# A change to a kernel

A Trainium2 kernel in raw Bass. Each change is traced through the code before it is run; then its result is given, and at the end why.

## The inputs

From the reference program:

~~~python
kernel_name = 'mk_perceiver_d4_seqx_r4_54b6b7'
~~~

The reference program's inputs, by name, type and shape:

~~~text
x: float32 [1, 128, 256]
ctx_1024: float32 [1, 12544, 256]
_lenS2: int32 [1]
mask_1x1xSxS2_if1: int32 [1, 1, 128, 12544]
L0_xattn_Wq: float32 [256, 256]
L0_xattn_Wk: float32 [256, 256]
L0_xattn_Wv: float32 [256, 256]
L0_xattn_gru_wi: float32 [768, 256]
L0_xattn_gru_wh: float32 [768, 256]
L0_xattn_gru_bi: float32 [768]
L0_xattn_gru_bh: float32 [768]
L0_xattn_slot_norm_w: float32 [256]
L0_xattn_input_norm_w: float32 [256]
L0_attn_qK: float32 [256, 256]
L0_attn_qV: float32 [256, 256]
L0_attn_kK: float32 [256, 256]
L0_attn_kV: float32 [256, 256]
L0_attn_vK: float32 [256, 256]
L0_attn_vV: float32 [256, 256]
L0_attn_pK: float32 [256, 256]
L0_attn_pV: float32 [256, 256]
L0_attn_fK: float32 [1024, 256]
L0_attn_fV: float32 [1024, 256]
L0_ffn_w_gate: float32 [768, 256]
L0_ffn_w_up: float32 [768, 256]
L0_ffn_w_down: float32 [256, 768]
L1_xattn_W: float32 [256, 256]
L1_xattn_b: float32 [256]
L1_attn_Wqkv: float32 [768, 256]
L1_attn_bqkv: float32 [768]
L1_attn_Wo: float32 [256, 256]
L1_attn_bo: float32 [256]
L1_ffn_Wg: float32 [256, 16]
L1_ffn_w1: float32 [16, 256, 1024]
L1_ffn_w2: float32 [16, 1024, 256]
L2_xattn_w_q: float32 [256, 256]
L2_xattn_w_k: float32 [256, 256]
L2_xattn_w_v: float32 [256, 256]
L2_xattn_w_o: float32 [256, 256]
L2_attn_Wq: float32 [256, 256]
L2_attn_Wk: float32 [256, 256]
L2_attn_Wv: float32 [256, 256]
L2_attn_Wb: float32 [256, 4]
L2_attn_conv_w_q: float32 [256, 4]
L2_attn_conv_w_k: float32 [256, 4]
L2_attn_conv_w_v: float32 [256, 4]
L2_attn_fir_short_w: float32 [4, 64, 5]
L2_attn_fir_long_w: float32 [4, 64, 64]
L2_attn_mlp_w1: float32 [272, 256]
L2_attn_mlp_b1: float32 [256]
L2_attn_mlp_w2: float32 [256, 4]
L2_attn_mlp_b2: float32 [4]
L2_attn_logit_temp: float32 [1]
L2_attn_conv_res_logit: float32 [4]
L2_attn_rms_w: float32 [64]
L2_attn_Wo: float32 [256, 256]
L2_ffn_wqkv: float32 [2, 256, 1536]
L2_ffn_q_scale: float32 [2, 64]
L2_ffn_k_scale: float32 [2, 64]
L2_ffn_wo: float32 [2, 512, 256]
L2_ffn_ln_g: float32 [2, 256]
L2_ffn_ln_b: float32 [2, 256]
L2_ffn_w1: float32 [2, 256, 1364]
L2_ffn_b1: float32 [2, 1364]
L2_ffn_w2: float32 [2, 682, 256]
L2_ffn_b2: float32 [2, 256]
L3_attn_Wq: float32 [256, 1024]
L3_attn_bq: float32 [1024]
L3_attn_Wkv: float32 [256, 256]
L3_attn_bkv: float32 [256]
L3_attn_Wo: float32 [1024, 256]
L3_ffn_t_emb: float32 [4, 256]
L3_ffn_sw1: float32 [256, 512]
L3_ffn_sb1: float32 [512]
L3_ffn_sw3: float32 [256, 512]
L3_ffn_sb3: float32 [512]
L3_ffn_sw2: float32 [512, 256]
L3_ffn_sb2: float32 [256]
L3_ffn_w1: float32 [8, 256, 256]
L3_ffn_b1: float32 [8, 256]
L3_ffn_w2: float32 [8, 256, 256]
L3_ffn_b2: float32 [8, 256]
~~~

## The kernel

This version passes the check below. Parts that the changes do not touch are left out, as marked.

~~~python
import itertools
from contextlib import ExitStack
import numpy as np
import concourse.bass as bass
from concourse import mybir
ALU = mybir.AluOpType
ACT = mybir.ActivationFunctionType
F32 = mybir.dt.float32
BF16 = mybir.dt.bfloat16
I32 = mybir.dt.int32
X_AXIS = mybir.AxisListType.X
PSUM_BANK = 512
P = 128
D = 256
DC = D // P
CTX = 12544
TILE = 7
GROUP = TILE * P
GROUPS = CTX // GROUP
KEYS_A = PSUM_BANK
KEYS_B = GROUP - KEYS_A
# ... lines 22 to 28 stand in the diff
        self.mem = ExitStack()
        return self
    def sb(self, name, shape, dt=F32):
        return self.mem.enter_context(self.nc.sbuf_tensor(f"{self.name}_{name}", shape, dt))
    def psum(self, name, banks=1):
# ... lines 34 to 45 stand in the diff
    for name, n in spec:
        parts[name] = buf[:, at:at + n]
        at += n
    return parts
# ... lines 50 to 56 stand in the diff
    def parts(self, name):
        return parts_of(self.buf(name), HOMES[name][0])
    def beyond(self, name, n):
        spec, at = HOMES[name]
        end = at + sum(w for _, w in spec)
        assert end + n <= REGION
        return self.region[:, end:end + n]
    def fetch(self, eng, name):
        eng.dma_start(self.buf(name), self.T[f"w_{name}"]).then_inc(self.arrived[name], 16)
    def wait(self, eng, name):
        eng.wait_ge(self.arrived[name], 16)
def linked(eng, sem):
    count = [0]
    def link(ins):
        count[0] += 1
        ins.then_inc(sem, 1)
        eng.wait_ge(sem, count[0])
    return link
def await_count(eng, sem, count):
    if not (isinstance(count, int) and count <= 0):
        eng.wait_ge(sem, count)
def chunks(ap, n):
    return ap.rearrange("p (c n) -> p c n", n=n)
def spread(ap, n):
    return ap.unsqueeze(2).to_broadcast([ap.shape[0], ap.shape[1], n])
def repeat(ap, n):
    return ap.unsqueeze(1).to_broadcast([ap.shape[0], n, ap.shape[1]])
def product(pe, out, pairs):
    for i, (lhs, rhs) in enumerate(pairs):
        last = pe.matmul(out, lhs, rhs, start=i == 0, stop=i == len(pairs) - 1)
    return last
def transposes(pe, out, src, ident, n):
    for c in range(n):
        last = pe.transpose(out[:, c, :], src[:, c * P:(c + 1) * P], ident)
    return last
def norm_buffers(st, tag):
    return st.sb(f"{tag}_stats", [P, 6]), st.sb(f"{tag}_mv", [P, 4])
def norm_vector(dve, link, st, tag, x, out, bufs, eps=LN_EPS):
    stats, mv = bufs
    link(dve.bn_stats(stats[:, :], x))
    link(dve.bn_aggr(mv[:, 0:2], stats[:, :]))
    dve.tensor_scalar(mv[:, 2:3], mv[:, 1:2], eps, None, ALU.add).then_inc(st(f"{tag}_var"), 1)
    dve.wait_ge(st(f"{tag}_std"), 1)
    link(dve.reciprocal(mv[:, 2:3], mv[:, 3:4]))
    dve.tensor_scalar(out, x, mv[:, 0:1], mv[:, 2:3], ALU.subtract, ALU.mult).then_inc(st(f"{tag}_done"), 1)
    dve.wait_ge(st(f"{tag}_done"), 1)
def norm_scalar(act, st, tag, bufs):
    act.wait_ge(st(f"{tag}_var"), 1)
    act.activation(bufs[1][:, 3:4], bufs[1][:, 2:3], ACT.Sqrt).then_inc(st(f"{tag}_std"), 1)
def softmax_vector(dve, link, st, tag, src, e, small, scale, mask=None, meanwhile=None):
    heads, n = e.shape[1], e.shape[2]
    if mask is not None:
        link(dve.scalar_tensor_tensor(out=e, in0=src, scalar=scale, in1=repeat(mask, heads),
                                      op0=ALU.mult, op1=ALU.add))
        src = e
    link(dve.tensor_reduce(small[:, 0, :], src, X_AXIS, ALU.max))
    dve.tensor_tensor(e, src, spread(small[:, 0, :], n), ALU.subtract).then_inc(st(f"{tag}_shifted"), 1)
    if meanwhile:
        meanwhile()
    dve.wait_ge(st(f"{tag}_exp"), 1)
    link(dve.tensor_reduce(small[:, 1, :], e, X_AXIS, ALU.add))
    link(dve.reciprocal(small[:, 0, :], small[:, 1, :]))
    dve.tensor_tensor(e, e, spread(small[:, 0, :], n), ALU.mult).then_inc(st(f"{tag}_probs"), 1)
    dve.wait_ge(st(f"{tag}_probs"), 1)
def softmax_scalar(act, st, tag, e, scale):
    act.wait_ge(st(f"{tag}_shifted"), 1)
    act.activation(e, e, ACT.Exp, scale=scale).then_inc(st(f"{tag}_exp"), 1)
def residual_vector(dve, st, x, add, ready):
    dve.wait_ge(st(ready), 1)
    dve.tensor_tensor(x, x, add, ALU.add).then_inc(st("residual"), 1)
    dve.wait_ge(st("residual"), 1)
SLOT_SPEC = [("wq", DC * D), ("wk", DC * D), ("slot_w", D), ("in_w", DC)]
GATE_SPEC = [("wv", DC * D), ("wi", DC * 3 * D), ("wh", DC * 3 * D), ("bi", 3 * D), ("bh", 3 * D)]
SLOT_ITERS = 3
SLOT_EPS = 1e-6
# ... lines 132 to 136 left out
def stage_slots(nc, K, T):
    with Stage(nc, "slots") as st:
# ... lines 139 to 416 left out
def stage_pattention(nc, K, T):
    with Stage(nc, "patt") as st:
# ... lines 419 to 595 left out
def stage_quantised(nc, K, T):
    with Stage(nc, "quant") as st:
# ... lines 598 to 692 left out
    def __init__(self, st, K, T, scale, qT, pad=None, load_rows=False):
        self.load_rows = load_rows
        self.st, self.K, self.T, self.scale, self.qT, self.pad = st, K, T, scale, qT, pad
# ... lines 696 to 718 left out
        st, K = self.st, self.K
# ... lines 720 to 826 left out
def stage_padded_xattn(nc, K, T):
    with Stage(nc, "padded") as st:
# ... lines 829 to 878 left out
def stage_plain_xattn(nc, K, T):
    with Stage(nc, "plain") as st:
# ... lines 881 to 910 left out
def stage_folded_attention(nc, K, T):
    with Stage(nc, "folded") as st:
# ... lines 913 to 938 left out
        with nc.Block() as block:
# ... lines 940 to 954 left out
                act.wait_ge(st("sdpa_probsT_mm"), 1)
                act.copy(prT[:, 8:16], headsT[:, 8:16]).then_inc(st("sdpa_probsT"), 1)
            @block.gpsimd
            def _(pool):
                pool.wait_ge(st("folded_in"), 16)
                for p in range(SLOTS):
                    if p == SLOTS - 1:
                        pool.wait_ge(st("o2_in"), 16)
                    K.ring.fetch_w1(pool, p)
                    K.ring.fetch_w2(pool, p)
            @block.tensor
            def _(pe):
                pe.wait_ge(st("ln_done"), 1)
                transposes(pe, T_mm[:, 0], h, K.ident, DC).then_inc(st("hT_mm"), 1)
                K.weights.wait(pe, "fold")
                pe.wait_ge(st("hT"), 1)
                for lo, hi in ((0, 512), (512, 3 * D)):
                    last = product(pe, mm[:, lo:hi], [(hT[:, c], wqkv[:, c, lo:hi]) for c in range(DC)])
                last.then_inc(st("qkv_mm"), 1)
                pe.wait_ge(st("q"), 1)
                for a in range(2):
                    last = transposes(pe, T_mm[:, a], q[:, a], K.ident, DC)
                last.then_inc(st("qkT_mm"), 1)
                pe.wait_ge(st("kblk"), 1)
                for c in range(DC):
                    for j in range(2):
                        last = pe.matmul(heads[:, 8 * c + 4 * j:8 * c + 4 * j + 4, :], qT[:, c], kblk[:, c, 4 * j:4 * j + 4, :],
                                         start=True, stop=True)
                last.then_inc(st("sdpa_scores"), 1)
                probs_transposed(pe, st, "sdpa", headsT, pr, K.ident)
                pe.wait_ge(st("sdpa_probsT"), 2)
                for hd in range(HEADS16):
                    last = pe.matmul(o_mm[:, hd * HEAD16:(hd + 1) * HEAD16], prT[:, hd, :], q[:, 2, hd * HEAD16:(hd + 1) * HEAD16],
                                     start=True, stop=True)
                last.then_inc(st("o_mm"), 1)
                pe.wait_ge(st("o2_in"), 16)
                transposes(pe, oT_mm, o2, K.ident, DC).then_inc(st("oT_mm"), 1)
                pe.wait_ge(st("oT"), 1)
                product(pe, y_mm, [(oT[:, c], wo[:, c]) for c in range(DC)]).then_inc(st("y_mm"), 1)
            @block.vector
            def _(dve):
                link = linked(dve, st("vector_step"))
                norm_vector(dve, link, st, "ln", K.x, h[:, :], lnb)
                dve.wait_ge(st("hT_mm"), 1)
                dve.tensor_copy(hT[:, :], T_mm[:, 0]).then_inc(st("hT"), 1)
                K.weights.wait(dve, "fold")
                dve.wait_ge(st("qkv_mm"), 1)
                dve.tensor_tensor(qkv[:, :], mm[:, 0:3 * D], W["bqkv"], ALU.add).then_inc(st("qkv"), 1)
                dve.wait_ge(st("folded_in"), 16)
                dve.tensor_copy(q[:, :].rearrange("p a (h d) -> p h a d", d=HEAD16), folded[:, :]).then_inc(st("q"), 1)
                dve.wait_ge(st("qkT_mm"), 1)
                link(dve.tensor_copy(qT[:, :], T_mm[:, 0]))
                for c in range(DC):
                    last = dve.tensor_tensor(kblk[:, c], repeat(T_mm[:, 1, c], 8), spread(W["head_mask"], P), ALU.mult)
                last.then_inc(st("kblk"), 1)
                dve.wait_ge(st("sdpa_scores"), 1)
                softmax_vector(dve, link, st, "sdpa", heads, pr[:, :], small[:, :, :], 1.0)
                dve.wait_ge(st("sdpa_probsT_mm"), 1)
                dve.tensor_copy(prT[:, 0:8], headsT[:, 0:8]).then_inc(st("sdpa_probsT"), 1)
                dve.wait_ge(st("o_mm"), 1)
                dve.tensor_copy(o[:, :], o_mm).then_inc(st("o"), 1)
                dve.wait_ge(st("oT_mm"), 1)
                dve.tensor_copy(oT[:, :], oT_mm).then_inc(st("oT"), 1)
                link(dve.tensor_tensor(K.x, K.x, W["bo"], ALU.add))
                residual_vector(dve, st, K.x, y_mm, "y_mm")
EXPERTS, PLACES, WIDE = 16, P // 16, 1024
FC = WIDE // P
MOE_SPEC = [("wg", DC * EXPERTS), ("places", PLACES)]
COUPLES = EXPERTS // 2
SLOTS = 4
SLOT_W1, SLOT_W2 = 2 * DC * WIDE, 2 * FC * D
QUARTERS, QUARTER = 4, 32
class ExpertRing:
    def __init__(self, nc, T, w1, w2, spare):
        self.T = T
        first, second = (buf.rearrange("p (a c n) -> p a c n", a=2, n=n) for buf, n in
# ... lines 1031 to 1038 stand in the diff
        for a in range(2):
            eng.dma_start(self.w1[p % SLOTS][:, a], self.T["moe_w1"][2 * p + a].rearrange("(c p) f -> p c f", p=P)).then_inc(self.w1_in[self.turn(p)[0]], 16)
    def fetch_w2(self, eng, p):
        for a in range(2):
            eng.dma_start(self.w2[p % SLOTS][:, a], self.T["moe_w2"][2 * p + a].rearrange("(c p) f -> p c f", p=P)).then_inc(self.w2_in[self.turn(p)[0]], 16)
    def wait_w1(self, eng, p):
        eng.wait_ge(self.w1_in[self.turn(p)[0]], 32 * self.turn(p)[1])
    def wait_w2(self, eng, p):
        eng.wait_ge(self.w2_in[self.turn(p)[0]], 32 * self.turn(p)[1])
def stage_experts(nc, K, T):
    with Stage(nc, "moe") as st:
        W = K.weights.parts("moe")
        wg = chunks(W["wg"], EXPERTS)
        w1, w2 = K.ring.w1, K.ring.w2
        h = st.sb("h", [P, D])
        hT = st.sb("hT", [P, DC, P])
        g = st.sb("g", [P, EXPERTS])
        best = st.sb("best", [P, EXPERTS])
        seen = st.sb("seen", [P, EXPERTS])
        zero = st.sb("zero", [P, EXPERTS])
        small = st.sb("small", [P, 8])
        here = st.sb("here", [P, PLACES])
        send = st.sb("send", [P, EXPERTS, QUARTERS, QUARTER])
        back = st.sb("back", [P, EXPERTS, P])
        mine = st.sb("mine", [P, DC, EXPERTS, QUARTER])
        hidden = st.sb("hidden", [P, 2, PSUM_BANK])
        hiddenT = st.sb("hiddenT", [P, 2, FC // 2, QUARTERS, QUARTER])
        result = st.sb("result", [P, 2, 2 * D])
        lnb = norm_buffers(st, "ln")
        mm = st.psum("mm", 1)
        mmT = mm[:, 0:D].rearrange("p (c k) -> p c k", k=P)
        gate_mm, before_mm = mm[:, D:D + EXPERTS], mm[:, D + EXPERTS:D + 2 * EXPERTS]
        wide = st.psum("wide", 4)
        hid = [wide[:, n * PSUM_BANK:(n + 1) * PSUM_BANK] for n in range(2)]
        res = [wide[:, n * PSUM_BANK:(n + 1) * PSUM_BANK] for n in (2, 3)]
        turned = st.psum("turned", 1)
        y_mm = st.psum("y", 1)[:, 0:D]
        with nc.Block() as block:
            @block.sync
            def _(sp):
                for p in range(SLOTS, COUPLES):
                    sp.wait_ge(st("hid_mm"), p - SLOTS + 1)
                    K.ring.fetch_w1(sp, p)
                    sp.wait_ge(st("res_mm"), p - SLOTS + 1)
                    K.ring.fetch_w2(sp, p)
                K.weights.fetch(sp, "cross")
            @block.gpsimd
            def _(pool):
                pool.memset(send[:, :], 0.0).then_inc(st("blank"), 1)
                pool.memset(mine[:, :], 0.0).then_inc(st("blank"), 1)
            @block.scalar
            def _(act):
                norm_scalar(act, st, "ln", lnb)
                act.wait_ge(st("shifted"), 1)
                act.activation(g[:, :], g[:, :], ACT.Exp, accum_out=small[:, 1:2]).then_inc(st("exp"), 1)
                act.wait_ge(st("sent_mm"), 1)
                act.copy(back[:, :], wide[:, :].rearrange("p (e k) -> p e k", k=P)).then_inc(st("back"), 1)
                for p in range(COUPLES):
                    act.wait_ge(st("turned_mm"), p + 1)
                    if p >= 2:
                        act.wait_ge(st("res_mm"), p - 1)
                    act.copy(hiddenT[:, p % 2].rearrange("p k a s -> p (k a s)"), turned[:, :]).then_inc(st("hiddenT"), 1)
            @block.tensor
            def _(pe):
                pe.wait_ge(st("ln_done"), 1)
                transposes(pe, mmT, h, K.ident, DC).then_inc(st("hT_mm"), 1)
                K.weights.wait(pe, "moe")
                pe.wait_ge(st("hT"), 1)
                product(pe, gate_mm, [(hT[:, c], wg[:, c]) for c in range(DC)]).then_inc(st("gate_mm"), 1)
                pe.wait_ge(st("best"), 1)
                pe.matmul(before_mm, K.before, best[:, :], start=True, stop=True).then_inc(st("before_mm"), 1)
                pe.wait_ge(st("send"), 1)
                for c in range(DC):
                    last = pe.matmul(mmT[:, c], h[:, c * P:(c + 1) * P], send[:, :, 0, 0:PLACES], start=True, stop=True)
                last.then_inc(st("mine_mm"), 1)
# ... lines 1114 to 1116 left out
                pe.wait_ge(st("mine"), 1)
                pe.wait_ge(st("back"), 1)
                def hide(p):
# ... lines 1120 to 1122 left out
                    for c in range(DC):
                        for j in range(QUARTERS):
                            a, half = j // 2, j % 2
                            last = pe.matmul(hid[p % 2][QUARTER * j:QUARTER * (j + 1), :], mine[:, c, 2 * p + a],
                                             w1[p % SLOTS][:, a, c, half * PSUM_BANK:(half + 1) * PSUM_BANK], start=c == 0, stop=c == DC - 1)
# ... lines 1128 to 1135 left out
                def narrow(p):
# ... lines 1137 to 1140 left out
                    for a in range(2):
                        for half in range(2):
                            for k in range(QUARTERS):
                                last = pe.matmul(res[p % 2][QUARTER * k:QUARTER * (k + 1), a * D:(a + 1) * D], hiddenT[:, p % 2, k, 2 * a + half],
                                                 w2[p % SLOTS][:, a, half * (FC // 2) + k], start=half == 0, stop=half == 1)
# ... lines 1146 to 1162 left out
            def _(dve):
# ... lines 1164 to 1189 left out
                dve.tensor_copy(mine[:, :, :, 0:PLACES], mmT.rearrange("p c (e s) -> p c e s", s=PLACES)).then_inc(st("mine"), 1)
# ... lines 1191 to 1213 left out
COLS = 32
# ... lines 1215 to 1219 left out
class Ring:
    def __init__(self, st):
# ... lines 1222 to 1225 left out
        for u in range(STEPS + 2):
            if u == 0:
                for p in range(VALUE_PIECES):
                    self.add(("values", 0, p), "act")
# ... lines 1230 to 1236 left out
    def projected_in(self, u):
# ... lines 1238 to 1240 left out
        kind, p = ("keys", "values")[s // 2], 2 * (s % 2)
# ... lines 1242 to 1261 left out
def stage_cross_heads(nc, K, T):
    with Stage(nc, "cross") as st:
# ... lines 1264 to 1269 left out
        values = st.sb("values", [P, 2, TILE, HEADS16, COLS])
# ... lines 1271 to 1302 left out
        def stored_values(item):
            _, g, p = item
            n = min(2, TILE - 2 * p)
            return (bank(item)[:, 0:n * D].rearrange("p (t h d) -> p t h d", t=n, d=HEAD16),
                    values[:, g % 2, 2 * p:2 * p + n, :, 0:HEAD16])
        def masked_before(u, half, j):
            return 2 * SETS * u + SETS * half + j
        with nc.Block() as block:
            @block.sync
            def _(sp):
                K.weights.fetch(sp, "delta")
                for g in range(GROUPS):
                    if g >= 2:
                        ring.await_filled(sp, ("values", g - 2, VALUE_PIECES - 1))
# ... lines 1317 to 1321 left out
            def _(pool):
                for b in range(2):
                    pool.memset(values[:, b, :, :, HEAD16 + 1:], 0.0).then_inc(st("ones"), 1)
                    pool.memset(values[:, b, :, :, HEAD16:HEAD16 + 1], 1.0).then_inc(st("ones"), 1)
# ... lines 1326 to 1331 left out
            def _(pe):
# ... lines 1333 to 1371 left out
                def attend(u):
# ... lines 1373 to 1375 left out
                    if s == 0:
                        for p in range(VALUE_PIECES):
                            ring.await_item(pe, ("values", g, p))
                        if g:
                            pe.wait_ge(st("added"), g)
                    for t in range(TILE):
                        for j in range(SETS):
                            last = pe.matmul(attended[COLS * j:COLS * (j + 1), s * P:(s + 1) * P], values[:, g % 2, t, set_head(s, j)],
# ... lines 1384 to 1397 left out
                for u in range(STEPS + 2):
                    if u < STEPS:
                        score(u, 0)
                    if u == 0:
                        for p in range(VALUE_PIECES):
                            project(("values", 0, p))
# ... lines 1404 to 1424 left out
            def _(act):
# ... lines 1426 to 1445 left out
                for u in range(STEPS + 2):
                    if u == 0:
                        act.wait_ge(st("ones"), 4)
                        for p in range(VALUE_PIECES):
                            store(("values", 0, p))
# ... lines 1451 to 1461 left out
                    for item in ring.projected_in(u):
                        if item[0] == "values" and item[1] >= 2:
# ... lines 1464 to 1466 left out
            def _(dve):
# ... lines 1468 to 1531 left out
                for u in range(STEPS + 2):
# ... lines 1533 to 1542 left out
                    for item in ring.projected_in(u):
                        if item[0] == "values" and item[1] >= 2:
# ... lines 1545 to 1574 left out
def stage_delta(nc, K, T):
    with Stage(nc, "delta") as st:
# ... lines 1577 to 1807 left out
                    filter_some(14)
                    if n == LEVELS - 2:
                        dve.wait_ge(st("filtered"), FIR_OPS)
                        dve.tensor_tensor(firs[:, 1], firs[:, 1], late[:, :], ALU.add).then_inc(st("firs"), 1)
                    if n == LEVELS - 1:
                        dve.wait_ge(st("firs_mm"), 1)
                        link(dve.tensor_copy(z[:, 0:2].rearrange("p a h d -> p (a h d)"), b[1][:, :]))
                    dve.wait_ge(st("IEI_mm"), n)
                    link(dve.tensor_tensor(inv[:, 0], inv[:, 0], two(b[5][:, :]), ALU.subtract))
                    dve.tensor_tensor(inv[:, 1], inv[:, 1], two(b[6][:, :]), ALU.subtract).then_inc(st("inv"), 1)
                    dve.wait_ge(st("inv"), n + 1)
                dve.wait_ge(st("u_mm"), 1)
                dve.tensor_copy(u[:, :], b[7][:, 0:D]).then_inc(st("u"), 1)
                dve.wait_ge(st("delta_mm"), 1)
                link(dve.tensor_copy(z[:, 2], heads_of(b[7][:, D:2 * D])))
                z16, zz16 = (t[:, :].rearrange("p a h d -> p (a h) d") for t in (z, zz))
                f16 = lambda t: t[:, :].rearrange("p a h -> p (a h)")
                stat = lambda k: stats[:, :, :, k].rearrange("p h a -> p a h")
                dve.tensor_reduce(f16(msq), z16, X_AXIS, ALU.add, apply_absolute_value=True).then_inc(st("sums"), 1)
                dve.tensor_reduce(f16(mean), z16, X_AXIS, ALU.add).then_inc(st("sums"), 1)
                dve.wait_ge(st("sums"), 1)
                dve.tensor_scalar(stat(2), msq[:, :], 1.0 / HEAD64, None, ALU.mult)
                dve.wait_ge(st("sums"), 2)
                link(dve.tensor_scalar(f16(mean), f16(mean), 1.0 / HEAD64, None, ALU.mult))
                dve.tensor_copy(stat(0), mean[:, :])
                link(dve.tensor_tensor(zz16, z16, spread(f16(mean), HEAD64), ALU.subtract))
                link(dve.tensor_tensor(zz16, zz16, zz16, ALU.mult))
                dve.tensor_tensor(f16(mean), f16(mean), f16(mean), ALU.mult)
                link(dve.tensor_reduce(f16(var), zz16, X_AXIS, ALU.add))
                link(dve.tensor_scalar(f16(var), f16(var), 1.0 / HEAD64, None, ALU.mult))
                dve.tensor_tensor(f16(msq), f16(mean), f16(var), ALU.add).then_inc(st("msq"), 1)
                dve.tensor_copy(stat(1), var[:, :]).then_inc(st("stat_rows"), 1)
                dve.wait_ge(st("stat_rows"), 1)
                dve.wait_ge(st("l2"), 1)
                dve.memset(marks[:, 3:4], 0.0).then_inc(st("stats"), 1)
                dve.wait_ge(st("statsT_mm"), 1)
                dve.tensor_copy(statsT[:, :], b[5][0:GATE_IN, :].rearrange("p (h k) -> p h k", k=P)).then_inc(st("statsT"), 1)
                dve.wait_ge(st("log"), 1)
                link(dve.tensor_scalar(temp[:, 3:4], W["temp"], 0.0, None, ALU.max))
                link(dve.tensor_tensor(temp[:, 4:5], temp[:, 3:4], temp[:, 2:3], ALU.add))
                link(dve.tensor_scalar(temp[:, 4:5], temp[:, 4:5], 1e-6, None, ALU.add))
                link(dve.reciprocal(temp[:, 5:6], temp[:, 4:5]))
                dve.wait_ge(st("logits_mm"), 1)
                flat = probs[:, :].rearrange("p h k -> p (h k)")
                link(dve.tensor_tensor(flat, b[2][:, 0:16], W["b2"], ALU.add))
                link(dve.tensor_scalar(flat, flat, temp[:, 5:6], None, ALU.mult))
                softmax_vector(dve, link, st, "mix", probs[:, :], probs[:, :], small[:, :, :], 1.0)
                link(dve.tensor_scalar(flat, flat, 1.0 - 2 * FLOOR, None, ALU.mult))
                link(dve.tensor_scalar(probs[:, :, 0:2], probs[:, :, 0:2], FLOOR, None, ALU.add))
                dve.wait_ge(st("res"), 1)
                link(dve.tensor_tensor(probs[:, :, 0], probs[:, :, 0], res[:, :], ALU.add))
                for a in range(4):
                    link(dve.tensor_tensor(zz[:, a], z[:, a], spread(probs[:, :, a], HEAD64), ALU.mult))
                link(dve.tensor_tensor(zz[:, 0:2], zz[:, 0:2], zz[:, 2:4], ALU.add))
                link(dve.tensor_tensor(heads_of(o[:, :]), zz[:, 0], zz[:, 1], ALU.add))
                link(dve.tensor_tensor(oo[:, :], o[:, :], o[:, :], ALU.mult))
                link(dve.tensor_reduce(norms[:, 0, 0:4], heads_of(oo[:, :]), X_AXIS, ALU.add))
                dve.tensor_scalar(norms[:, 0, 0:4], norms[:, 0, 0:4], 1.0 / HEAD64, 1e-5, ALU.mult, ALU.add).then_inc(st("o_msq"), 1)
                dve.wait_ge(st("o_rms"), 1)
                link(dve.reciprocal(norms[:, 2, 0:4], norms[:, 1, 0:4]))
                link(dve.tensor_tensor(heads_of(o[:, :]), heads_of(o[:, :]), spread(norms[:, 2, 0:4], HEAD64), ALU.mult))
                dve.tensor_tensor(o[:, :], o[:, :], W["rms_w"], ALU.mult).then_inc(st("o"), 1)
                dve.wait_ge(st("oT_mm"), 1)
                dve.tensor_copy(oT[:, :], two(b[3][:, 0:D])).then_inc(st("oT"), 1)
                residual_vector(dve, st, K.x, b[3][:, D:2 * D], "y_mm")
LAYERS, HEADS8 = 2, 8
INNER = HEADS8 * HEAD64
IC = INNER // P
HID = int(D * 4 * 2 / 3)
HC = -(-HID // P)
HPAD = HC * P
LOCAL_SPEC = [("wqkv", DC * 3 * INNER), ("wo", IC * D), ("w1", DC * 2 * HPAD), ("w2", HC * D), ("b1", 2 * HC),
              ("ln_g", D), ("ln_b", D), ("b2", D), ("qs", HEAD64), ("ks", HEAD64)]
ROTARY_SPEC = [("cq", HEAD64), ("sq", HEAD64), ("ck", HEAD64), ("sk", HEAD64), ("shift", P)]
LOCAL_SCALE = 8.0
# ... lines 1883 to 1889 stand in the diff
        eng.dma_start(self.layers[:, n], self.T["w_local"][n]).then_inc(self.arrived[n], 16)
    def wait(self, eng, n):
        eng.wait_ge(self.arrived[n], 16 if n else 32)
def stage_local(nc, K, T):
    with Stage(nc, "local") as st:
        R = parts_of(K.local.rotary, ROTARY_SPEC)
        layers = [parts_of(K.local.layers[:, n], LOCAL_SPEC) for n in range(LAYERS)]
        layers = [(W, chunks(W["wqkv"], 3 * INNER), chunks(W["wo"], D), chunks(W["w1"], 2 * HPAD), chunks(W["w2"], D)) for W in layers]
        x = st.sb("x", [P, D])
        hT = st.sb("hT", [P, DC, P])
        v = st.sb("v", [P, INNER])
        qk = st.sb("qk", [P, 2, HEADS8, HEAD64])
        turned = st.sb("turned", [P, 2, HEADS8, HEAD64])
        norms = st.sb("norms", [P, 3, 16])
        table = st.sb("table", [P, 4, HEAD64])
        qkT = st.sb("qkT", [P, 2, IC, P])
        pr = st.sb("pr", [P, HEADS8, P])
        prT = st.sb("prT", [P, HEADS8, P])
        small = st.sb("small", [P, 2, HEADS8])
        o = st.sb("o", [P, INNER])
        oT = st.sb("oT", [P, IC, P])
        n2 = st.sb("n2", [P, D])
        n2T = st.sb("n2T", [P, DC, P])
        gel = st.sb("gel", [P, HC, P])
        hidT = st.sb("hidT", [P, HC, P])
        lnb = norm_buffers(st, "ln")
        ln2b = norm_buffers(st, "ln2")
        big = [st.psum(f"big{i}", 2) for i in range(3)]
        mm = [st.psum(f"mm{i}", 1) for i in range(2)]
        three = lambda ap: ap.rearrange("p (c k) -> p c k", k=P)
        with nc.Block() as block:
            @block.sync
            def _(sp):
                K.local.fetch(sp, 1)
                K.weights.fetch(sp, "mqa")
                K.weights.fetch(sp, "hashed")
            @block.tensor
            def _(pe):
                for n, (W, wqkv, wo, w1, w2) in enumerate(layers):
                    if n == 0:
                        pe.wait_ge(st("ln_done"), 1)
                    else:
                        pe.wait_ge(st("layer"), n)
                    K.local.wait(pe, n)
                    transposes(pe, three(mm[0][:, 0:D]), x, K.ident, DC).then_inc(st("xT_mm"), 1)
                    pe.wait_ge(st("hT"), n + 1)
                    for a in range(3):
                        product(pe, big[a // 2][:, (a % 2) * 512:(a % 2) * 512 + 512],
                                [(hT[:, c], wqkv[:, c, a * INNER:(a + 1) * INNER]) for c in range(DC)]).then_inc(st("qkv_mm"), 1)
                    pe.wait_ge(st("rotated"), n + 1)
                    for a in range(2):
                        for c in range(IC):
                            last = pe.transpose(big[2][:, (a * IC + c) * P:(a * IC + c + 1) * P],
                                                qk[:, a].rearrange("p h d -> p (h d)")[:, c * P:(c + 1) * P], K.ident)
                    last.then_inc(st("qkT_mm"), 1)
                    pe.wait_ge(st("qkT"), n + 1)
                    for hd in range(HEADS8):
                        rows, c = slice(HEAD64 * (hd % 2), HEAD64 * (hd % 2) + HEAD64), hd // 2
                        last = pe.matmul(big[0][:, (hd % 2) * 512 + c * P:(hd % 2) * 512 + (c + 1) * P], qkT[rows, 0, c], qkT[rows, 1, c],
                                         start=True, stop=True)
                    last.then_inc(st("scores_mm"), 1)
                    pe.wait_ge(st(f"sdpa{n}_probs"), 1)
                    for hd in range(HEADS8):
                        last = pe.transpose(big[1][:, hd * P:(hd + 1) * P], pr[:, hd], K.ident)
                    last.then_inc(st("prT_mm"), 1)
                    pe.wait_ge(st("prT"), n + 1)
                    for hd in range(HEADS8):
                        last = pe.matmul(mm[1][:, hd * HEAD64:(hd + 1) * HEAD64], prT[:, (hd % 2) * IC + hd // 2],
                                         v[:, hd * HEAD64:(hd + 1) * HEAD64], start=True, stop=True)
                    last.then_inc(st("o_mm"), 1)
                    pe.wait_ge(st("o"), n + 1)
                    transposes(pe, three(mm[0][:, :]), o, K.ident, IC).then_inc(st("oT_mm"), 1)
                    pe.wait_ge(st("oT"), n + 1)
                    product(pe, mm[1][:, 0:D], [(oT[:, c], wo[:, c]) for c in range(IC)]).then_inc(st("wo_mm"), 1)
                    pe.wait_ge(st("x_mid"), n + 1)
# ... lines 1965 to 2058 left out
def stage_mqa(nc, K, T):
    with Stage(nc, "mqa") as st:
# ... lines 2061 to 2075 left out
        with nc.Block() as block:
            @block.sync
            def _(sp):
                sp.dma_start(K.route, T["w_route"]).then_inc(K.route_in, 16)
# ... lines 2080 to 2131 left out
def stage_hashed(nc, K, T):
    with Stage(nc, "hashed") as st:
# ... lines 2134 to 2141 left out
        ordered = st.sb("ordered", [P, DC, H_EXPERTS + 1, PER])
# ... lines 2143 to 2156 left out
        with nc.Block() as block:
# ... lines 2158 to 2201 left out
            def _(dve):
# ... lines 2203 to 2213 left out
                dve.wait_ge(K.route_in, 16)
# ... lines 2215 to 2230 left out
    return sum(n for _, n in spec)
HOMES = {
# ... lines 2233 to 2237 left out
REGION = max(at + width(spec) for spec, at in HOMES.values())
# ... lines 2239 to 2248 left out
def layouts(a):
# ... lines 2250 to 2259 left out
        wq=in_chunks(g("Wq").T), wk=in_chunks(g("Wk")), slot_w=on_all(g("slot_norm_w")), in_w=columns(g("input_norm_w"))))
    out["w_gates"] = packed(GATE_SPEC, dict(
        wv=in_chunks(g("Wv").T), wi=in_chunks(g("gru_wi").T), wh=in_chunks(g("gru_wh").T), bi=on_all(g("gru_bi")), bh=on_all(g("gru_bh"))))
    g = lambda n: a["L0_attn_" + n]
    out["w_patt"] = packed(PATT, dict(
        [(s + "k", in_chunks(g(s + "K").T)) for s in "kqvpf"] + [(s + "v", in_chunks(g(s + "V"))) for s in "kqvpf"],
        head_mask=(i // HEAD16 == np.arange(8)[None, :]).astype(f)))
    g = lambda n: a["L0_ffn_" + n]
    out["w_quant"] = packed(QUANT_SPEC, dict(up=in_chunks(g("w_up")), gate=in_chunks(g("w_gate")), down=in_chunks(g("w_down"))))
    g = lambda n: a["L1_xattn_" + n]
    out["w_padded"] = packed(PADDED_SPEC, dict(w=in_chunks(g("W").T), b=on_all(g("b")), keypos=on_all(np.arange(GROUP, dtype=f)),
                                               qpos=np.arange(P, dtype=f)[:, None]))
    out["lens"] = np.ascontiguousarray(np.broadcast_to(a["_lenS2"].reshape(1, 1), (P, 1)))
    g = lambda n: a["L1_attn_" + n]
    out["w_fold"] = packed(FOLD_SPEC, dict(wqkv=in_chunks(g("Wqkv").T), bqkv=on_all(g("bqkv")), wo=in_chunks(g("Wo").T),
                                           bo=on_all(g("bo")), head_mask=(i // HEAD16 == np.arange(8)[None, :]).astype(f)))
    out["w_moe"] = packed(MOE_SPEC, dict(wg=in_chunks(a["L1_ffn_Wg"]), places=on_all(np.arange(PLACES, dtype=f))))
    out["moe_w1"], out["moe_w2"] = a["L1_ffn_w1"], a["L1_ffn_w2"]
    g = lambda n: a["L2_xattn_" + n]
    by_sets = np.concatenate([np.arange(HEAD16) + HEAD16 * set_head(s, j) for s in range(SETS) for j in range(SETS)])
    out["w_cross"] = packed(CROSS_SPEC, dict(wq=in_chunks(g("w_q").T), wk=in_chunks(g("w_k").T), wv=in_chunks(g("w_v").T),
                                             wo=in_chunks(g("w_o").T[by_sets]), pair_mask=((i // HEAD16) % 2 == np.arange(2)[None, :]).astype(f)))
    out["mask"] = np.ascontiguousarray(a["mask_1x1xSxS2_if1"].reshape(P, GROUPS, GROUP).transpose(1, 0, 2))
    g = lambda n: a["L2_attn_" + n]
    taps = lambda w: in_chunks(w.reshape(D, -1))
    w1 = g("mlp_w1")
    joins = [((i >> (n + 1)) == (j >> (n + 1))) & ((i >> n) % 2 == 1) & ((j >> n) % 2 == 0) for n in range(LEVELS)]
    out["w_delta"] = packed(DELTA_SPEC, dict(
        wq=in_chunks(g("Wq")), wk=in_chunks(g("Wk")), wv=in_chunks(g("Wv")), wb=in_chunks(g("Wb")),
        conv=np.concatenate([taps(g("conv_w_" + s)) for s in "qkv"], axis=1), short=taps(g("fir_short_w")), long=taps(g("fir_long_w")),
        w1=in_chunks(w1[:D]), w1s=np.concatenate([w1[D:], np.zeros((P - GATE_IN, D), f)]), b1=columns(g("mlp_b1")),
        w2=in_chunks(g("mlp_w2")), b2=np.tile(on_all(g("mlp_b2")), (1, 4)), temp=on_all(g("logit_temp")), res=on_all(g("conv_res_logit")),
        rms_w=np.tile(on_all(g("rms_w")), (1, 4)), wo=in_chunks(g("Wo")), upper=(i <= j).astype(f),
        join=np.concatenate([m.astype(f) for m in joins], axis=1), joinT=np.concatenate([m.T.astype(f) for m in joins], axis=1)))
    g = lambda n: a["L2_ffn_" + n]
    pad_cols = lambda w: np.concatenate([w, np.zeros((w.shape[0], HPAD - HID), f)], axis=1)
    per_layer = []
    for n in range(LAYERS):
        w1, bias1, w2 = g("w1")[n], g("b1")[n], g("w2")[n]
        w1 = np.concatenate([pad_cols(w1[:, :HID]), pad_cols(w1[:, HID:])], axis=1)
        b1 = np.concatenate([pad_cols(bias1[None, :HID]), pad_cols(bias1[None, HID:])], axis=1)[0]
        per_layer.append(packed(LOCAL_SPEC, dict(
            wqkv=in_chunks(g("wqkv")[n]), wo=in_chunks(g("wo")[n]), w1=in_chunks(w1), w2=in_chunks(pad_cols(w2.T).T), b1=columns(b1),
            ln_g=on_all(g("ln_g")[n]), ln_b=on_all(g("ln_b")[n]), b2=on_all(g("b2")[n]), qs=on_all(g("q_scale")[n]), ks=on_all(g("k_scale")[n]))))
    out["w_local"] = np.stack(per_layer)
    half = np.arange(0, HEAD64, 2, dtype=f)
    t = np.arange(P, dtype=f)
    freqs = np.tile(t[:, None] * (f(1.0) / f(10000.0) ** (half / f(HEAD64)))[None, :], (1, 2))
    growth = np.tile(((half + f(0.4 * HEAD64)) / f(1.4 * HEAD64))[None, :] ** ((t - P // 2) / f(P // 2))[:, None], (1, 2))
    sign = np.where(np.arange(HEAD64) < HEAD64 // 2, -1, 1).astype(f)[None, :]
    out["w_rotary"] = packed(ROTARY_SPEC, dict(cq=np.cos(freqs) * growth, sq=np.sin(freqs) * growth * sign,
                                               ck=np.cos(freqs) / growth, sk=np.sin(freqs) / growth * sign, shift=(i + 1 == j).astype(f)))
    g = lambda n: a["L3_attn_" + n]
    angle = np.arange(P, dtype=f)[:, None] * np.exp(f(-np.log(10000.0)) * np.arange(0, P, 2, dtype=f) / f(P))[None, :]
    pe = np.zeros((P, P), f)
    pe[:, 0::2], pe[:, 1::2] = np.sin(angle), np.cos(angle)
    out["w_mqa"] = packed(MQA_SPEC, dict(wq=in_chunks(g("Wq")), wkv=in_chunks(g("Wkv")), bq=columns(g("bq")), bk=columns(g("bkv")[:P]),
                                         bv=on_all(g("bkv")[P:]), peT=pe.T, wo=in_chunks(g("Wo"))))
    g = lambda n: a["L3_ffn_" + n]
    experts = lambda w: np.concatenate([in_chunks(m) for m in w], axis=1)
    out["w_hashed"] = packed(HASH_SPEC, dict(
        sw1=in_chunks(g("sw1")), sw3=in_chunks(g("sw3")), sw2=in_chunks(g("sw2")), sb1=columns(g("sb1")), sb3=columns(g("sb3")),
        sb2=on_all(g("sb2")), w1=experts(g("w1")), w2=experts(g("w2"))))
    by_quarter = lambda v: np.repeat(v.reshape(ROUNDS, QUARTERS, -1).transpose(1, 0, 2), QUARTER, axis=0).reshape(P, -1)
    token, slot = np.arange(P)[None, None, :], np.arange(P)[:, None, None]
    expert = QUARTERS * np.arange(ROUNDS)[None, :, None] + slot // QUARTER
    home = token == H_EXPERTS * (slot % PER) + 3 * (expert + slot % QUARTER // PER) % H_EXPERTS
    out["w_route"] = packed(ROUTE_SPEC, dict(b1=by_quarter(g("b1")), b2=by_quarter(g("b2")), home=home.astype(f).reshape(P, -1)))
    return out
SCRATCH = {"fold_qkv": (P, 3 * D), "fold_o": (P, D)}
class Kept:
    pass
def perceiver(nc, T, out):
    keep = ExitStack()
    with keep:
# ... lines 2335 to 2341 stand in the diff
        K.ident, K.causal, K.before = (consts[:, i * P:(i + 1) * P] for i in range(3))
        with Stage(nc, "first") as st:
            with nc.Block() as block:
                @block.sync
                def _(sp):
                    sp.dma_start(K.x, T["x"]).then_inc(st("x_in"), 16)
                    sp.dma_start(consts[:, :], T["consts"]).then_inc(st("consts_in"), 16)
                    K.weights.fetch(sp, "slots")
                    sp.wait_ge(st("x_in"), 16)
                    sp.wait_ge(st("consts_in"), 16)
        for span in (range(0, 4), range(4, 6), range(6, 7), range(7, 9), range(9, 10), range(10, 12)):
            with ExitStack() as held:
                def hold(name, shape):
                    return held.enter_context(nc.sbuf_tensor(name, shape, F32))
                if span[0] in (0, 9):
                    K.ctx = hold(f"ctx_rows_{span[0]}", [P, GROUPS * TILE, D + 1])
                if span[0] == 0:
                    K.rinv = hold("ctx_rinv", [P, GROUPS * TILE])
                if span[0] == 0:
                    K.block_max, K.block_inverse = (hold(n, [P, QCOLS // QBLOCK])[:, :] for n in ("block_max", "block_inverse"))
                if span[0] == 4:
                    K.ring = ExpertRing(nc, T, hold("ring_w1", [P, SLOTS - 1, 2, DC, WIDE]), hold("ring_w2", [P, SLOTS - 1, 2, FC, D]),
                                        K.weights.beyond("cross", SLOT_W1 + SLOT_W2))
                if span[0] == 7:
# ... lines 2366 to 2372 stand in the diff
            with nc.Block() as block:
                @block.sync
                def _(sp):
                    sp.dma_start(out, K.x).then_inc(out_written, 16)
                    sp.wait_ge(out_written, 16)
def kernel(**inputs):
    import concourse.bacc as bacc
    from concourse.bass_utils import run_bass_kernel_spmd
    arrays = layouts({k: np.asarray(v) for k, v in inputs.items()})
    nc = bacc.Bacc("TRN2", target_bir_lowering=False, num_devices=1)
    T = {}
    for name, a in arrays.items():
        T[name] = nc.dram_tensor(f"in_{name}", a.shape, mybir.dt.from_np(a.dtype), kind="ExternalInput").ap()
    out = nc.dram_tensor("out_0", (P, D), F32, kind="ExternalOutput").ap()
    for name, shape in SCRATCH.items():
        T[name] = nc.dram_tensor(name, shape, F32, kind="Internal").ap()
    perceiver(nc, T, out)
    r = run_bass_kernel_spmd(nc, [{f"in_{k}": v for k, v in arrays.items()}], core_ids=[0])
    return r.results[0]["out_0"].reshape(1, P, D)
~~~

## The check

Each version is built for the chip and then run in the instruction-level simulator with its race detector on. The run must end, and the outputs must be finite and agree with the reference within bounds. A version can fail by a data race, a semaphore race, a deadlock, NaN or inf, wrong values, a read of memory that it has not written, or a refusal by the build. The simulator fills memory that was never written with NaN and refuses most reads of bytes that still belong to an earlier tile.

## Change 1, to the kernel above

~~~diff
--- before.py
+++ after.py
@@ -22,7 +22,11 @@
 LN_EPS = 1e-5
 MASKED = -1e30
 ROUND = 12582912.0
+def semaphore(nc, name):
+    num = next(n for n in nc.free_semaphores if n not in Stage.cleared)
+    return nc.alloc_semaphore(name=name, num=num)
 class Stage:
+    cleared = []
     def __init__(self, nc, name):
         self.nc, self.name, self.sems = nc, name, {}
     def __enter__(self):
@@ -34,12 +38,13 @@
         return self.mem.enter_context(self.nc.psum_tensor(f"{self.name}_{name}", [P, banks * PSUM_BANK], F32))
     def __call__(self, name):
         if name not in self.sems:
-            self.sems[name] = self.nc.alloc_semaphore(name=f"{self.name}_{name}")
+            self.sems[name] = semaphore(self.nc, f"{self.name}_{name}")
         return self.sems[name]
     def __exit__(self, kind, *_):
         if kind is None:
-            self.nc.clear_and_free_semaphores(list(self.sems.values()))
-            self.nc.all_engine_barrier()
+            mine = list(self.sems.values())
+            Stage.cleared = [s.num for s in mine]
+            self.nc.clear_and_free_semaphores(mine)
         self.mem.close()
 def parts_of(buf, spec):
     at, parts = 0, {}
@@ -50,7 +55,7 @@
 class Weights:
     def __init__(self, nc, T, region):
         self.T, self.region = T, region
-        self.arrived = {n: nc.alloc_semaphore(name=f"arrived_{n}") for n in HOMES}
+        self.arrived = {n: semaphore(nc, f"arrived_{n}") for n in HOMES}
     def buf(self, name):
         spec, at = HOMES[name]
         return self.region[:, at:at + sum(n for _, n in spec)]
@@ -1031,8 +1036,8 @@
                          ((spare[:, 0:SLOT_W1], WIDE), (spare[:, SLOT_W1:SLOT_W1 + SLOT_W2], D)))
         self.w1 = [w1[:, s] for s in range(SLOTS - 1)] + [first]
         self.w2 = [w2[:, s] for s in range(SLOTS - 1)] + [second]
-        self.w1_in = [nc.alloc_semaphore(name=f"w1_in{n}") for n in range(2 * SLOTS)]
-        self.w2_in = [nc.alloc_semaphore(name=f"w2_in{n}") for n in range(2 * SLOTS)]
+        self.w1_in = [semaphore(nc, f"w1_in{n}") for n in range(2 * SLOTS)]
+        self.w2_in = [semaphore(nc, f"w2_in{n}") for n in range(2 * SLOTS)]
     def turn(self, p):
         return (p, 1) if p < SLOTS else (SLOTS + p % SLOTS, p // SLOTS)
     def fetch_w1(self, eng, p):
@@ -1883,7 +1888,7 @@
 class LocalWeights:
     def __init__(self, nc, T, rotary, layers):
         self.T, self.rotary, self.layers = T, rotary, layers
-        self.arrived = [nc.alloc_semaphore(name=f"arrived_local{n}") for n in range(LAYERS)]
+        self.arrived = [semaphore(nc, f"arrived_local{n}") for n in range(LAYERS)]
     def fetch(self, eng, n):
         if n == 0:
             eng.dma_start(self.rotary, self.T["w_rotary"]).then_inc(self.arrived[0], 16)
@@ -2335,7 +2340,7 @@
         def sb(name, shape, dt=F32):
             return keep.enter_context(nc.sbuf_tensor(name, shape, dt))
         K = Kept()
-        out_written = nc.alloc_semaphore(name="out_written")
+        out_written = semaphore(nc, "out_written")
         K.x = sb("x_kept", [P, D])[:, :]
         K.weights = Weights(nc, T, sb("weights_region", [P, REGION])[:, :])
         consts = sb("consts", [P, 3 * P])
@@ -2366,7 +2371,7 @@
                     K.local = LocalWeights(nc, T, hold("rotary", [P, width(ROTARY_SPEC)])[:, :], hold("local_layers", [P, LAYERS, width(LOCAL_SPEC)]))
                 if span[0] == 10:
                     K.route = hold("route", [P, width(ROUTE_SPEC)])[:, :]
-                    K.route_in = nc.alloc_semaphore(name="route_in")
+                    K.route_in = semaphore(nc, "route_in")
                 for n in span:
                     STAGE[n](nc, K, T)
         with Stage(nc, "last") as st:
~~~

### Trace

1. The diff, in order.
   - Hunk 1 adds `semaphore(nc, name)`, which takes the first number in `nc.free_semaphores` that is not in `Stage.cleared`, plus the class attribute `cleared = []`.
   - Hunk 2 makes stage semaphores use that helper. `__exit__` records the stage's numbers in `Stage.cleared`, clears and frees them, and no longer calls `all_engine_barrier()`.
   - Hunk 3: the `arrived_*` semaphores of `Weights` use the helper.
   - Hunk 4: the sixteen `w1_in`/`w2_in` semaphores of `ExpertRing` use it.
   - Hunk 5: the two `arrived_local*` use it.
   - Hunk 6: `out_written` uses it.
   - Hunk 7: `route_in` uses it.
   - No tile, shape, PSUM bank or compute instruction changes.

2. What the removed barrier ordered. The passing `__exit__` ran `clear_and_free_semaphores(...)` and then `all_engine_barrier()`. The barrier stood after the clear, so its first task was to keep any engine from using a freed number in the next stage before the clear had landed. It could also have kept stage N's memory accesses before those of stage N+1. Both tasks need another owner now.

3. Is there still a barrier before the clear? In stage "first" only `sp` waits: `sp.wait_ge(st("x_in"), 16)` and `sp.wait_ge(st("consts_in"), 16)`. The clear is the next thing after the `with nc.Block()` body. In `stage_folded_attention` `pe`, `dve`, `act` and `pool` all wait on stage semaphores, and no printed line gathers them before `__exit__`. The old barrier came after the clear, so it could not protect these waits. The passing version went through a detector that rejects a clear not ordered with a wait, so a rendezvous must exist at the Block's end or at the head of the clear call. Its body is not printed. This inference rests on the printed order and the passing check.

4. Memory between stages under that rendezvous. Stage "first" loads `K.x`, and `sp` waits for 16 on both loads. All engines then meet, and stage "slots" reads `K.x`. For a middle trip, folded ends with `residual_vector`, whose `dve.wait_ge(st("residual"), 1)` stands before the end of the vector stream. Its `K.x` write has landed before DVE arrives at the meeting. `stage_experts` then begins with `norm_vector` on `K.x`, on the same engine and after its own wait. `self.mem.close()` hands stage SBUF and PSUM to the next stage, and the accesses of all engines lie before the meeting. The clear itself touches no tile, so removing what follows it exposes no tile.

5. Semaphores across one boundary. Let stage N hold set S. At its exit `Stage.cleared` = S is set before the clear, and S returns to the free pool. In stage N+1 each `st(name)` allocates lazily while the body is built, during which `Stage.cleared` is still S; only N+1's own exit rebinds it. Every new number therefore lies outside S. An engine that runs ahead of the clear increments and waits on numbers the pending clear does not touch. The question of a late clear wiping a fresh increment closes at `if n not in Stage.cleared`.

6. Two boundaries. Stage N+2 may draw from S, since `Stage.cleared` now holds N+1's set. Is clear N finished by then? The clearing engine issues clear N before its share of stage N+1, and then joins the N+1 rendezvous of step 3. Every engine reaches stage N+2 only past that meeting. With real names: "folded" numbers are cleared at its exit, "moe" avoids them, and "cross" may reuse them after the end of moe. Keeping only one generation in the list is sufficient.

7. Is the number really zero at reuse? The number freed at N was cleared once, and nothing incremented it in N+1 because it was excluded. The last increments of a stage, such as `act.copy(...).then_inc(st("hiddenT"), 1)`, come before the stage's clear exactly as before. DMAs on stage semaphores are waited for in printed cases such as `folded_in` at 16 and `o2_in` at 16. The left-out stages keep their bodies.

8. Long-lived semaphores. `arrived_*` and `out_written` are allocated before any stage, with `cleared` empty. Does a long-lived semaphore created between stages pick a pending number? `ExpertRing` is built at `span[0] == 4`, after stage 3 exits, while `Stage.cleared` holds stage 3's set; its sixteen go through `semaphore`. The folded stage's `pool` then increments `w1_in` through `K.ring.fetch_w1(pool, p)` with no danger from clear 3. `LocalWeights` at span 7 and `route_in` at span 10 take the same path. An unhelped allocation here would have been the hole; the printed allocations outside the stages are all converted.

9. Prefetches in flight over a boundary. `K.weights.fetch(sp, "cross")` in moe, and the `ring.fetch` calls in folded, carry long-lived semaphores not in any `self.sems`, so no clear touches them. Cross starts with `K.weights.fetch(sp, "delta")`, which may overwrite regions that earlier stages read. Those reads precede the rendezvous, and `sp` passes it first.

10. Could the clear cover a numeric span rather than the listed numbers? The helper can leave stage numbers scattered around long-lived ones. The call receives an explicit list, and the passing code already had long-lived numbers allocated mid-program. Its body is not shown, so this remains a residual risk, not a found fault.

11. Build side. `Stage` is resolved when `semaphore` is called, so defining it earlier is fine. `next(...)` has no default and would raise if the free numbers ran out. The peak is two adjacent stages plus the long-lived ones: one for `out_written`, sixteen for the ring, two local, one route and one per `HOMES` entry. A core has 256 hardware semaphores, of which some are reserved. The printed folded stage names roughly twenty-five, and moe a similar count. Delta's names are partly left out, so the exact total cannot be formed, but two such sets plus about thirty-odd leave room. Whether `alloc_semaphore` accepts `num=` is not shown by the kernel, and the Trainium skill does not say.

12. End of program. Stage "last" uses only `out_written`, so its list is empty and `Stage.cleared` becomes `[]`, as a second build would need. The clear of "hashed" is pending beside `sp.dma_start(out, K.x)`, which uses `out_written`, a number never listed in a stage. `K.x` was finished before hashed's rendezvous.

13. Weighing. The riskiest new overlap is stage N's clear running beside stage N+1's first increments. It is closed by `if n not in Stage.cleared`, with the next stage's rendezvous covering reuse at N+2. What remains is unseen builder behaviour: the pool size, the `num` argument, and how the clear covers its list. No printed line leads to a failure, so the forecast is that the version passes; a semaphore race would be the likeliest failure otherwise.

Verdict before the run: it passes the check (chance of passing: 86 in 100).

### Result

The version passed the check.

## Why change 1 passed

A near version failed with a semaphore race:

~~~text
SemaphoreRace: SP (I-14432) increments semaphore 114:arrived_local0 from 0 to 16 but is not ordered after Pool (I-14424), which cleared it: on hardware the increment may land before that and be discarded.
~~~

From that version to this one:

~~~diff
--- before.py
+++ after.py
@@ -23,4 +23,7 @@
 MASKED = -1e30
 ROUND = 12582912.0
+def semaphore(nc, name):
+    num = next(n for n in nc.free_semaphores if n not in Stage.cleared)
+    return nc.alloc_semaphore(name=name, num=num)
 class Stage:
     cleared = []
@@ -36,6 +39,5 @@
     def __call__(self, name):
         if name not in self.sems:
-            num = next(n for n in self.nc.free_semaphores if n not in Stage.cleared)
-            self.sems[name] = self.nc.alloc_semaphore(name=f"{self.name}_{name}", num=num)
+            self.sems[name] = semaphore(self.nc, f"{self.name}_{name}")
         return self.sems[name]
     def __exit__(self, kind, *_):
@@ -54,5 +56,5 @@
     def __init__(self, nc, T, region):
         self.T, self.region = T, region
-        self.arrived = {n: nc.alloc_semaphore(name=f"arrived_{n}") for n in HOMES}
+        self.arrived = {n: semaphore(nc, f"arrived_{n}") for n in HOMES}
     def buf(self, name):
         spec, at = HOMES[name]
@@ -1035,6 +1037,6 @@
         self.w1 = [w1[:, s] for s in range(SLOTS - 1)] + [first]
         self.w2 = [w2[:, s] for s in range(SLOTS - 1)] + [second]
-        self.w1_in = [nc.alloc_semaphore(name=f"w1_in{n}") for n in range(2 * SLOTS)]
-        self.w2_in = [nc.alloc_semaphore(name=f"w2_in{n}") for n in range(2 * SLOTS)]
+        self.w1_in = [semaphore(nc, f"w1_in{n}") for n in range(2 * SLOTS)]
+        self.w2_in = [semaphore(nc, f"w2_in{n}") for n in range(2 * SLOTS)]
     def turn(self, p):
         return (p, 1) if p < SLOTS else (SLOTS + p % SLOTS, p // SLOTS)
@@ -1887,5 +1889,5 @@
     def __init__(self, nc, T, rotary, layers):
         self.T, self.rotary, self.layers = T, rotary, layers
-        self.arrived = [nc.alloc_semaphore(name=f"arrived_local{n}") for n in range(LAYERS)]
+        self.arrived = [semaphore(nc, f"arrived_local{n}") for n in range(LAYERS)]
     def fetch(self, eng, n):
         if n == 0:
@@ -2339,5 +2341,5 @@
             return keep.enter_context(nc.sbuf_tensor(name, shape, dt))
         K = Kept()
-        out_written = nc.alloc_semaphore(name="out_written")
+        out_written = semaphore(nc, "out_written")
         K.x = sb("x_kept", [P, D])[:, :]
         K.weights = Weights(nc, T, sb("weights_region", [P, REGION])[:, :])
@@ -2370,5 +2372,5 @@
                 if span[0] == 10:
                     K.route = hold("route", [P, width(ROUTE_SPEC)])[:, :]
-                    K.route_in = nc.alloc_semaphore(name="route_in")
+                    K.route_in = semaphore(nc, "route_in")
                 for n in span:
                     STAGE[n](nc, K, T)
~~~

With the barrier after `clear_and_free_semaphores` gone, nothing makes another engine wait for Pool's clear before it enters the next stage. The code's rule is that a number just cleared stays out of use for one stage: `next(n for n in nc.free_semaphores if n not in Stage.cleared)`. The message gives the reason: an increment not ordered after the clear may land before it and be discarded.

The easiest break was a long-lived semaphore allocated between two stages. The near version filtered only stage semaphores, and `LocalWeights` still called `nc.alloc_semaphore(...)`. It is built at `span[0] == 7`, right after stage 6 freed its numbers. `arrived_local0` took 114, which Pool had cleared in (I-14424), and SP's (I-14432) raised it from 0 to 16 with no order between them. Had that increment been lost, `wait_ge(self.arrived[n], 16 if n else 32)` could not have been met (not run). The helper now skips the numbers that stage 6 has just freed.

`ExpertRing` had the same plain allocation, but the printed folded fetches are issued by `pool`, the engine the message names as clearing, which likely kept them ordered. `route_in`, incremented by `sp`, was likely exposed as `arrived_local0` was (not run). In the kernel before the change, `self.nc.all_engine_barrier()` after the clear protected all of these.

On a chip. No chip run of this version is shown, and a pass in the simulator leaves that open.

The trace in hindsight. The forecast was right. Step 8 decided it: it asked whether a long-lived semaphore made between stages could take a number whose clear is pending, and checked that each printed allocation goes through `semaphore`. Steps 5 and 6 gave the one-generation argument. Recounted: folded shows 25 stage names, and the ring holds 2 × 8 = 16 semaphores. The pass settles the doubts of steps 10 and 11: `num=` is accepted, the pool suffices, and the clear trips no race. Step 3's meeting before the clear is inferred from the passing check, step 6 rests on it, and step 7 relies on left-out stage bodies. Step 8 missed that Pool, from which the printed folded fetches come, is the engine that clears, while SP's fetch was the exposed one.

To carry over. When the barrier after a semaphore clear is replaced by a rule on which numbers may be reused, check every allocation made between stages, long-lived ones included, and which engine first increments each.
